# A change to a kernel

A Trainium2 kernel in raw Bass. Each change is traced through the code before it is run; then its result is given, and at the end why.

## The inputs

From the reference program:

~~~python
kernel_name = 'mk_macaron_d1_jaxref_r8_386d3d'
_drawn_inputs = setup_inputs
def setup_inputs(seed: int=0):
    np.random.seed(seed)
    _w = jnp.asarray
    def _L0_attn_setup():
        import jax, jax.numpy as jnp
        import numpy as np
        HEADS = 16
        DIM_HEADS = 64
        NUM_BUCKETS = 32
        MAX_DISTANCE = 128
        def _relative_position_bucket(rel_pos, num_buckets=NUM_BUCKETS, max_distance=MAX_DISTANCE):
            n = jnp.maximum(-rel_pos, 0)
            max_exact = num_buckets // 2
            is_small = n < max_exact
            nf = jnp.maximum(n, 1).astype(jnp.float32)
            val_if_large = max_exact + (jnp.log(nf / max_exact) / np.log(max_distance / max_exact) * (num_buckets - max_exact)).astype(jnp.int32)
            val_if_large = jnp.minimum(val_if_large, num_buckets - 1)
            return jnp.where(is_small, n, val_if_large)
        key = jax.random.key(seed)
        ks = jax.random.split(key, 6)
        B, N, D = (2, 256, 128)
        inner = HEADS * DIM_HEADS
        x = jax.random.normal(ks[0], (B, N, D), dtype=jnp.float32)
        Wq = jax.random.normal(ks[1], (D, inner), dtype=jnp.float32) * 0.02
        Wkv = jax.random.normal(ks[2], (D, 2 * DIM_HEADS), dtype=jnp.float32) * 0.02
        Wout = jax.random.normal(ks[3], (inner, D), dtype=jnp.float32) * 0.02
        bout = jnp.zeros((D,), dtype=jnp.float32)
        rel_emb = jax.random.normal(ks[4], (NUM_BUCKETS, HEADS), dtype=jnp.float32) * 0.02
        return {'x': x, 'Wq': Wq, 'Wkv': Wkv, 'Wout': Wout, 'bout': bout, 'rel_emb': rel_emb}
    _L0_attn_in = _L0_attn_setup()
    def _L0_ffn_setup():
        import jax, jax.numpy as jnp
        import numpy as np
        E = 8
        K = 2
        D = 128
        key = jax.random.key(seed)
        k0, k1, k2, k3 = jax.random.split(key, 4)
        x = jax.random.normal(k0, (2, 256, D), dtype=jnp.float32)
        gate_w = jax.random.normal(k1, (D, E), dtype=jnp.float32) * 0.02
        fc_w = jax.random.normal(k2, (E, D, 4 * D), dtype=jnp.float32) * 0.02
        proj_w = jax.random.normal(k3, (E, 4 * D, D), dtype=jnp.float32) * 0.02
        return {'x': x, 'gate_w': gate_w, 'fc_w': fc_w, 'proj_w': proj_w}
    _L0_ffn_in = _L0_ffn_setup()
    _d = {'L0_attn_x': _L0_attn_in['x'], 'L0_attn_Wq': _L0_attn_in['Wq'], 'L0_attn_Wkv': _L0_attn_in['Wkv'], 'L0_attn_Wout': _L0_attn_in['Wout'], 'L0_attn_bout': _L0_attn_in['bout'], 'L0_attn_rel_emb': _L0_attn_in['rel_emb'], 'L0_ffn_gate_w': _L0_ffn_in['gate_w'], 'L0_ffn_fc_w': _L0_ffn_in['fc_w'], 'L0_ffn_proj_w': _L0_ffn_in['proj_w']}
    _x0 = _d['L0_attn_x']
    _d['L0_attn_x'] = jax.random.normal(jax.random.fold_in(jax.random.key(seed), 1), (8, 512, 128), dtype=_x0.dtype)
    del _x0
    return _d
def setup_inputs(seed=0):
    import zlib
    import numpy as np
    out = dict(_drawn_inputs(seed))
    spreads = {'L0_attn_bout': (0.0, 0.1)}
    factors = {'L0_attn_Wq': 8.0, 'L0_attn_Wkv': 3.43, 'L0_attn_Wout': 3.478, 'L0_attn_rel_emb': 8.0}
    for name, (base, spread) in spreads.items():
        noise = np.random.default_rng([zlib.crc32(name.encode()), seed]).standard_normal(out[name].shape)
        drawn = base * np.exp(spread * noise) if base else spread * noise
        out[name] = jnp.asarray(drawn.astype(out[name].dtype))
    for name, factor in factors.items():
        out[name] = (out[name] * factor).astype(out[name].dtype)
    return out
~~~

## The kernel

This version passes the check below. Parts that the changes do not touch are left out, as marked.

~~~python
from contextlib import ExitStack
import math
import numpy as np
import concourse.bass as bass
from concourse import mybir
P = 128
D = 128
BATCH, SEQ = 8, 512
TILES = BATCH * SEQ // P
E, TOPK, F = 8, 2, 512
FC = F // P
ETILES = TILES * TOPK + E
PAIRS = TILES * TOPK
H, DH = 16, 64
HG, NG = 4, 4
QT = SEQ // P
BUCKETS, MAX_DISTANCE = 32, 128
RING = 3
EPS = 1e-5
MASKED = -3.0e38
LAG_AV = 2.0
LAG_Y = 0.9
LAG_R = 0.6
LEAD = 7.0
TAIL = 2.0
U_FIX = 0.0
S_FIX = 1.1
K_AT = -0.7
K_GAP = 1.4
Q_AT = -2.1
Q0_AT = 2.0
Q_GAP = 1.1
XT_AT = 1.1
LN_AT = 6.4
V_AT = -2.1
LATER = {("S", "act"): 0.6, ("T", "dve"): 1.15, ("T", "act"): 0.5, ("Y", "dve"): 0.3, ("S", "dve"): 0.1,
# ... lines 37 to 43 left out
ALU = mybir.AluOpType
ACT = mybir.ActivationFunctionType
AX = mybir.AxisListType.X
ds = bass.ds
def bucket(n):
    exact = BUCKETS // 2
    if n < exact:
        return n
    large = exact + int(math.log(n / exact) / math.log(MAX_DISTANCE / exact) * (BUCKETS - exact))
    return min(large, BUCKETS - 1)
def bucket_runs():
    runs = []
    for n in range(SEQ):
        if runs and runs[-1][0] == bucket(n):
            runs[-1][2] = n + 1
        else:
            runs.append([bucket(n), n, n + 1])
    return runs
def build(nc, x, Wq, Wkv, Wout, bout, rel_emb, gate_w, fc_w, proj_w, out):
    ctx = ExitStack()
    with ctx:
        def sb(name, shape, dt=F32):
            return ctx.enter_context(nc.sbuf_tensor(name, shape, dt))
        def sem(name):
            return ctx.enter_context(nc.semaphore(name))
        xn_dram = [nc.dram_tensor(f"xn_dram{r}", [TILES * P, D], F32).ap() for r in range(2)]
        y2_dram = [nc.dram_tensor(f"y2_dram{r}", [TILES * P * TOPK, D], F32).ap() for r in range(2)]
        ROW = SEQ + P
        bias_dram = nc.dram_tensor("bias_dram", [H, P, ROW], F32).ap()
        x_sb = sb("x_sb", [P, TILES, D])
        ident = sb("ident", [P, P])
        ones_bf = sb("ones_bf", [P, P], BF16)
        before = sb("before", [P, P], BF16)
# ... lines 77 to 79 left out
        rev8 = sb("rev8", [P, E])
        tile_start = sb("tile_start", [P, ETILES])
        gate_sb = sb("gate_sb", [P, E])
        w1_sb = sb("w1_sb", [P, E, F])
        w2_sb = sb("w2_sb", [P, E, FC, D])
        wqs = sb("wqs", [P, 2, H * DH], F32R)
# ... lines 86 to 99 left out
        with ffn:
            def fb(name, shape, dt=F32):
                return ffn.enter_context(nc.sbuf_tensor(name, shape, dt))
            yo = fb("yo", [P, 4, D])
            xngT = fb("xngT", [P, 2, 4 * P])
            lg = fb("lg", [P, TILES, E])
# ... lines 106 to 119 left out
            posf = fb("posf", [P, 2, PAIRS])
            tilef = fb("tilef", [P, PAIRS])
            in_tile = fb("in_tile", [P, PAIRS, P], BF16)
            which = fb("which", [P, PAIRS, 2, ETILES], BF16)
            inv = fb("inv", [P, 2, ETILES])
            invt = fb("invt", [P, 2, ETILES])
            sidx = fb("sidx", [P, ETILES], I32)
            gidx = fb("gidx", [P, ETILES], I32)
            etf = fb("etf", [P, ETILES])
            etile = fb("etile", [P, ETILES], I32)
            wtmp = fb("wtmp", [P, 2, TILES])
            xr = fb("xr", [P, 4, D])
            xrT = fb("xrT", [P, 2, P])
            hg = fb("hg", [P, 2, F])
            ecmp = hg[:].rearrange("p a f -> p (a f)")[:, 0:ETILES * E].rearrange("p (t e) -> p t e", e=E)
            hT = fb("hT", [P, 2, F])
            xn = in_tile[:].bitcast(F32).rearrange("p a b -> p (a b)").rearrange("p (t d) -> p t d", d=D)
            yc = in_tile[:].bitcast(F32).rearrange("p a b -> p (a b)").rearrange(
                "p (u q d) -> p u q d", u=4, q=4)
            rawq = which[:, 0:28, :, :].bitcast(F32).rearrange("p a b c -> p (a b c)")[:, 0:H * DH]
            rawkv = xr[:, 0, :]
            embT = fb("embT", [H, BUCKETS])
            brow = hg[0:H, :, :].rearrange("p a f -> p (a f)")[:, 0:SEQ + P]
        att = ExitStack()
        with att:
            def ab(name, shape, dt=F32):
                return att.enter_context(nc.sbuf_tensor(name, shape, dt))
            xa = ab("xa", [P, QT, D])
# ... lines 148 to 159 left out
        bank = [ctx.enter_context(nc.psum_tensor(f"bank{i}", [P, 512], F32)) for i in range(8)]
# ... lines 161 to 174 left out
        lg_diff, lg_exp, hot_done, prefix_ps, onehot_done, inv_ps, route_done = (
            sem(n) for n in ("lg_diff", "lg_exp", "hot_done", "prefix_ps", "onehot_done", "inv_ps", "route_done"))
        xrT_ps, xrT_done, up_ps, gelu_done, hT_ps, hT_done, y_ps, yo_done = (
            sem(n) for n in ("xrT_ps", "xrT_done", "up_ps", "gelu_done", "hT_ps", "hT_done", "y_ps", "yo_done"))
        y2_in = [sem(f"y2_in{i}") for i in range(4)]
        out_done = sem("out_done")
        comb1, combined = sem("comb1"), sem("combined")
        weights_done, pool_comb, pool_combined = sem("weights_done"), sem("pool_comb"), sem("pool_combined")
        xa_done, misc_ps, misc_hi, misc_free, proj_ps, proj_done, s_ps, s_done, exp_done, rsum_done, norm_done = (
            sem(n) for n in ("xa_done", "misc_ps", "misc_hi", "misc_free", "proj_ps", "proj_done", "s_ps", "s_done", "exp_done",
                             "rsum_done", "norm_done"))
        pt_ps, ph_done, pl_done, av_ps, bout_done, ot_done = (
            sem(n) for n in ("pt_ps", "ph_done", "pl_done", "av_ps", "bout_done", "ot_done"))
        block = ctx.enter_context(nc.Block())
        LAST = ETILES + 6
        def landed(r, k):
            return (r * ETILES // 4 + k // 4 + 1) * 16
        carriers = {}
        def apart(eng):
            eng.reg_alu(carriers[eng], carriers[eng], 1, op=ALU.bitwise_and)
        def carrier(eng):
            carriers[eng] = eng.alloc_register("carrier")
            eng.reg_mov(carriers[eng], 1)
        def carried(eng):
            eng.wait_ge(const_done, carriers[eng])
        def on(k, lag):
            return 0 <= k - lag < ETILES
        def attention_plan():
            span = [U_FIX + t + 1 for t in range(QT)]
            group = sum(span)
            start = [n // QT * group + sum(span[:n % QT]) for n in range(NG * QT)]
            period = NG * group + TAIL
            plan = [(V_AT, ("V", 0))]
            for n, at in enumerate(start):
                t = n % QT
                for jj in range(t + 1):
                    when = at + jj * span[t] / (t + 1)
                    plan.append((when, ("T", n, jj)))
                    plan.append((when + LAG_AV, ("AV", n, jj)))
                plan.append((when + LAG_AV + 0.01, ("O", n)))
                plan.append((when + LAG_AV + LAG_Y, ("Y", n)))
            def lead(at, task):
                plan.append((at + period, (task[0], 1) + task[2:]) if at < 0 else (at, task))
            lead(2 * group - LEAD + LN_AT - period, ("LN", 0))
            lead(3 * group - LEAD + XT_AT - period, ("xT", 0))
            for g in range(NG):
                for c in range(2):
                    at = g * group - LEAD + Q_AT + Q_GAP * c if g else 3 * group - LEAD + Q0_AT + Q_GAP * c - period
                    lead(at, ("Q", 0, g, c))
            lead(-LEAD + K_AT, ("K", 0))
            weight = [S_FIX + (t + 1) for t in range(QT)]
            for g in range(NG):
                a, z = g * group - LEAD + (K_GAP if g == 0 else 0), (g + 1) * group - LEAD
                for t in range(QT):
                    for h in range(HG):
                        done = sum(weight[:t]) + weight[t] * (h + 0.5) / HG
                        lead(a + (z - a) * done / sum(weight), ("S", 0, g * QT + t, h))
                    lead(a + (z - a) * sum(weight[:t + 1]) / sum(weight) + LAG_R, ("R", 0, g * QT + t))
            return sorted(plan, key=lambda x: x[0])
        def prologue_plan(plan):
            ahead = [x for _, x in plan if x[0] in AHEAD and x[1] == 1]
            return [(float(i), (x[0], 0) + x[2:]) for i, x in enumerate(ahead)]
        AHEAD = ("LN", "xT", "K", "Q", "S", "R")
        PLAN = attention_plan()
        FIRST = prologue_plan(PLAN)
        FINAL = [x for x in PLAN if not (x[1][0] in AHEAD and x[1][1] == 1)]
        USERS = ("xT", "K", "V", "Q")
        HIGHS = {"xT": 1, "K": 1, "V": 1, "Q": 2}
        def tally(plan):
            m = hi = 0
            out = []
            for _, x in plan:
                out.append((m, hi))
                if x[0] in USERS:
                    m, hi = m + 1, hi + HIGHS[x[0]]
            return out, m, hi
        TALLY, NM, NHI = tally(PLAN)
        _, PRE, PREHI = tally(FIRST)
        NS = NG * QT * HG
        NU = NG * QT
        NB = NG * QT * (QT + 1) // 2
        def walk(plan, b, engine):
            counts, _, _ = tally(plan)
            order = sorted(range(len(plan)), key=lambda i: plan[i][0] + LATER.get((plan[i][1][0], engine), 0.0))
            for i in order:
                m, hi = counts[i]
                yield plan[i][1], (m if plan is FIRST else b * NM + (PRE + m)), (hi if plan is FIRST else b * NHI + (PREHI + hi))
        def place_of(plan, b, task):
            m = tally(plan)[0][[x for _, x in plan].index(task)][0] + 1
            return m if plan is FIRST else b * NM + (PRE + m)
        FRONTS = 3
        FRONT_BANK = [bank[0], bank[1], bank[7]]
        PT_BANK = [bank[2], bank[3], bank[4]]
        OT_BANK = [bank[5], bank[6]]
        def fronts(plan):
            return [x for _, x in plan if x[0] in USERS + ("S",)]
        assert len(fronts(PLAN)) % FRONTS == 0
        assert all(x[:2] == ("S", 1) for x in fronts(PLAN)[-FRONTS:])
        def front_bank(plan, task):
            turn = fronts(plan).index(task)
            return FRONT_BANK[(turn - len(fronts(plan)) if plan is FIRST else turn) % FRONTS]
        def front_free(plan, b, task):
            turn = fronts(plan).index(task) - FRONTS
            if turn < 0 and plan is FIRST:
                return None
            kind, nb, *rest = fronts(plan)[turn] if turn >= 0 else ("S", 0, *fronts(PLAN)[turn][2:])
            if kind == "S":
                return s_done, (b + nb) * NS + (HG * rest[0] + rest[1] + 1)
            return misc_free, place_of(plan, b, (kind, nb, *rest))
        def attention(eng, run):
            run(FIRST, 0)
            with eng.Fori(0, BATCH - 1) as b:
                run(PLAN, b)
            run(FINAL, BATCH - 1)
        def blk(n, jj):
            g, t = divmod(n, QT)
            return g * (QT * (QT + 1) // 2) + t * (t + 1) // 2 + jj
        @block.sync
        def _(sp):
# ... lines 294 to 296 left out
            for i in range(1, 4):
                sp.dma_start(x_sb[:, 8 * i:8 * i + 8, :], xt[:, 8 * i:8 * i + 8, :]).then_inc(x_in[i], 16)
            sp.dma_start(w1_sb[:], fc_w.rearrange("e d f -> d e f")).then_inc(w1_in, 16)
            sp.dma_start(w2_sb[:], proj_w.rearrange("e (c p) d -> p e c d", p=P)).then_inc(w2_in, 16)
            def bias_sp():
                sp.wait_ge(brow_done, 1)
                sp.dma_start(bias_dram, brow.unsqueeze(1).to_broadcast([H, P, ROW])).then_inc(brow_out, 16)
                sp.wait_ge(brow_out, 16)
                src = bass.AP(tensor=bias_dram.tensor, offset=bias_dram.offset + P - 1,
                              ap=[[ROW - 1, P], [P * ROW, H], [1, SEQ]])
                sp.dma_start(bias_tab[:], src).then_inc(bias_in, 16)
            def ffn_sp(r):
                xd = xn_dram[r].rearrange("(t p) d -> p t d", p=P)
                with sp.Fori(0, TILES // 8) as i:
                    sp.wait_ge(xn_done, i * 8 + (r * TILES + 8))
                    sp.dma_start(xd[:, ds(i * 8, 8), :], xn[:, ds(i * 8, 8), :]).then_inc(xn_out, 16)
                if r == 0:
                    bias_sp()
                for s in range(4):
                    sp.wait_ge(scattered[s], 4 * ETILES * (r + 1))
                yd = y2_dram[r].rearrange("(t p k) d -> p t (k d)", p=P, k=TOPK)
                for gi in range(4):
# ... lines 319 to 336 left out
        def _(gp):
            g = nc.gpsimd
            g.memset(ident[:], 0.0).then_inc(const_done, 1)
            g.memset(before[:], 1.0).then_inc(const_done, 1)
            g.memset(ones_bf[:], 1.0).then_inc(const_done, 1)
            gp.wait_ge(const_done, 3)
            g.affine_select(out=ident[:], in_=ident[:], compare_op=ALU.not_equal, fill=1.0,
                            base=0, pattern=[[-1, P]], channel_multiplier=1).then_inc(const_done, 1)
            g.affine_select(out=before[:], in_=before[:], compare_op=ALU.is_gt, fill=0.0,
# ... lines 346 to 350 left out
            g.iota(rev8[:], pattern=[[-1, E]], base=E, channel_multiplier=0, **iota).then_inc(const_done, 1)
            g.iota(tile_start[:], pattern=[[P, ETILES]], base=0, channel_multiplier=0, **iota).then_inc(const_done, 1)
            g.memset(eps_t[:], EPS).then_inc(const_done, 1)
            g.memset(scan[:, :, 0:17, :], 0.0).then_inc(const_done, 1)
# ... lines 355 to 368 left out
            def ffn_pool(r):
                k0 = r * ETILES
                if r:
                    gp.wait_ge(proj_done, BATCH * NU)
                    g.memset(scan[:, :, 0:17, :], 0.0).then_inc(const_done, 1)
                    g.memset(escan[:, :, 0:5], 0.0).then_inc(const_done, 1)
                for c in range(TOPK):
                    own = slice(c * TILES, (c + 1) * TILES)
                    gp.wait_ge(tiles_done, TOPK * r + c + 1)
                    g.tensor_tensor(out=which[:, own, 1, :], in0=which[:, own, 0, :],
                                    in1=tile_val[:, own].unsqueeze(2).to_broadcast([P, TILES, ETILES]),
                                    op=ALU.mult).then_inc(pool_onehot, 1)
                gp.wait_ge(xn_out, 64 * (r + 1))
                gp.wait_ge(route_done, r + 1)
                for k in range(LAST):
                    if on(k, 0):
                        if k >= 4:
                            gp.wait_ge(xrT_ps, k0 + k - 3)
                        g.indirect_dma_start(out=xr[:, k % 4, :], out_offset=None, in_=xn_dram[r],
                                             in_offset=bass.IndirectOffsetOnAxis(ap=gidx[:, k:k + 1], axis=0),
                                             ).then_inc(gathered[k % 4], 16)
                    if on(k, 6):
                        n = k - 6
                        gp.wait_ge(yo_done, k0 + n + 1)
                        g.indirect_dma_start(out=y2_dram[r], in_=yo[:, n % 4, :], in_offset=None,
                                             out_offset=bass.IndirectOffsetOnAxis(ap=sidx[:, n:n + 1], axis=0),
                                             bounds_check=TILES * P * TOPK - 1, oob_is_err=False).then_inc(scattered[n % 4], 16)
                gp.wait_ge(weights_done, r + 1)
                for i in range(TILES // 16):
                    own = slice(i * 16 + 12, i * 16 + 16)
                    gp.wait_ge(y2_in[3], (i + r * (TILES // 16) + 1) * 16)
                    for c, w in ((0, gw1), (1, gw2)):
                        part = yc[:, 3, :, c * D:(c + 1) * D]
                        g.tensor_tensor(out=part, in0=part, in1=w[:, own].unsqueeze(2).to_broadcast([P, 4, D]),
                                        op=ALU.mult).then_inc(pool_comb, 1)
# ... lines 404 to 408 left out
            def attention_pool(plan, b):
                for task, _, _ in walk(plan, b, "pool"):
                    if task[0] == "LN":
                        gp.wait_ge(xa_done, (b + (task[1] + 1)) * QT)
                        xb = x_sb[:, ds((b + task[1]) * QT, QT), :]
                        g.tensor_tensor(out=xb, in0=xb, in1=bout_sb[:].unsqueeze(1).to_broadcast([P, QT, D]),
                                        op=ALU.add).then_inc(bout_done, 1)
# ... lines 416 to 424 left out
        def _(act):
            a = nc.scalar
            def ln_act(r):
                act.wait_ge(const_done, 13)
                act.wait_ge(ln_var, r + 1)
                a.activation(lnt[:, 3, :], lnt[:, 2, :], ACT.Ln, bias=eps_t[:, 0:1]).then_inc(ln_ln, 1)
                act.wait_ge(ln_ln, 2 * r + 1)
                a.activation(lnt[:, 4, :], lnt[:, 3, :], ACT.Exp, scale=-0.5).then_inc(ln_ln, 1)
            def ffn_act(r):
                ln_act(2 * r)
                with act.Fori(0, TILES // 8) as i:
                    for u in range(2):
                        act.wait_ge(xnT_ps, r * (TILES // 4) + i * 2 + (u + 1))
                        a.activation(xngT[:, u, :], bank[u][:], ACT.Copy).then_inc(xnT_sb, 1)
                if r == 0:
                    act.wait_ge(wa_in, 96)
                    a.activation(wqs[:, 0, :], rawq, ACT.Copy).then_inc(split_hi, 1)
                    a.activation(wks[:, 0, 0:DH], rawkv[:, 0:DH], ACT.Copy).then_inc(split_hi, 1)
                    a.activation(wks[:, 0, DH:P], rawkv[:, 0:DH], ACT.Copy).then_inc(split_hi, 1)
                    a.activation(wvs[:, 0, :], rawkv[:, DH:P], ACT.Copy).then_inc(split_hi, 1)
                act.wait_ge(lg_diff, r + 1)
                a.activation(wtmp[:, 1, :], wtmp[:, 0, :], ACT.Exp).then_inc(lg_exp, 1)
                k0 = r * ETILES
                for k in range(LAST):
                    if on(k, 2):
                        n = k - 2
                        act.wait_ge(xrT_ps, k0 + n + 1)
                        if n >= 2:
                            act.wait_ge(up_ps, k0 + n - 1)
                        a.activation(xrT[:, n % 2, :], bank[n % 2][:, 0:P], ACT.Copy).then_inc(xrT_done, 1)
                    if on(k, 3):
                        n = k - 3
                        act.wait_ge(up_ps, k0 + n + 1)
                        if n >= 2:
                            act.wait_ge(hT_ps, k0 + n - 1)
                        a.activation(hg[:, n % 2, :], bank[2 + n % 2][:], ACT.Gelu).then_inc(gelu_done, 1)
            def attention_act(plan, b):
                for task, m, hi in walk(plan, b, "act"):
                    kind = task[0]
                    if kind in USERS:
                        front = front_bank(plan, task)
                    if kind in ("xT", "K", "V"):
                        act.wait_ge(misc_ps, m + 1)
                        dst = {"xT": xTh[:], "K": kst[:, 0, :], "V": vst[:, :, 0:DH]}[kind]
                        src = front[:, 0:QT * DH].rearrange("p (t d) -> p t d", d=DH) if kind == "V" else front[:]
                        a.activation(dst, src, ACT.Copy).then_inc(misc_hi, 1)
                    elif kind == "Q":
                        _, _, g, c = task
                        act.wait_ge(misc_ps, m + 1)
                        for o in range(2):
                            a.activation(qst[0:DH, g % 2, 2 * c + o, :], front[DH * o:DH * o + DH, :], ACT.Copy,
                                         scale=DH ** -0.5).then_inc(misc_hi, 1)
                    elif kind == "S":
                        _, nb, n, h = task
                        w = (n % QT + 1) * P
                        act.wait_ge(s_done, (b + nb) * NS + (HG * n + h + 1))
                        a.activation(prob[n % QT][:, h, :], prob[n % QT][:, h, :], ACT.Exp, scale=-1.0,
                                     bias=negmax[:, (HG * n + h) % 8:(HG * n + h) % 8 + 1],
                                     accum_out=lsum[:, n % 4, h:h + 1]).then_inc(exp_done, 1)
                    elif kind == "T":
                        _, n, jj = task
                        i = blk(n, jj)
                        act.wait_ge(pt_ps, b * NB + (i + 1))
                        if i >= RING:
                            act.wait_ge(av_ps, b * NB + (i - RING + 1))
                        a.activation(ph[:, i % RING, :], PT_BANK[i % 3][:], ACT.Copy).then_inc(ph_done, 1)
                    elif kind == "O":
                        n = task[1]
                        act.wait_ge(av_ps, b * NB + (blk(n, n % QT) + 1))
                        if n >= 2:
                            act.wait_ge(proj_ps, b * NU + (n - 1))
                        a.activation(ot[:, n % 2, :], OT_BANK[n % 2][:], ACT.Copy).then_inc(ot_done, 1)
            ffn_act(0)
            ln_act(1)
            attention(act, attention_act)
            ffn_act(1)
        @block.vector
        def _(dve):
            v = nc.vector
            carrier(dve)
            def step_done(ins):
                vstep[0] += 1
                ins.then_inc(dstep, 1)
                dve.wait_ge(dstep, vstep[0])
            def async_done(ins):
                vstep[0] += 1
                ins.then_inc(dstep, 1)
            def waited():
                dve.wait_ge(dstep, vstep[0])
            def tile_stats(t):
                v.bn_stats(out=stats[:, ds(t, 1), :].rearrange("p a s -> p (a s)"),
                           in_=x_sb[:, ds(t, 1), :].rearrange("p a d -> p (a d)")).then_inc(dstep, 1)
            def layer_norm_stats(r):
                if r < 2:
# ... lines 519 to 541 left out
            def bias_row():
                dve.wait_ge(wa_in, 96)
                async_done(v.memset(brow[:, SEQ:], MASKED))
                for k, n0, n1 in bucket_runs():
                    async_done(v.tensor_scalar(brow[:, SEQ - n1:SEQ - n0], embT[:, k:k + 1].to_broadcast([H, n1 - n0]),
                                               DH ** 0.5, None, ALU.mult))
                waited()
                v.engine_nop().then_inc(brow_done, 1)
            def routing(r):
# ... lines 551 to 607 left out
                for own in choices:
                    v.tensor_tensor(which[:, own, 0, :], tile_start[:].unsqueeze(1).to_broadcast([P, TILES, ETILES]),
                                    tilef[:, own].unsqueeze(2).to_broadcast([P, TILES, ETILES]),
                                    ALU.is_equal).then_inc(tiles_done, 1)
                for c, own in enumerate(choices):
# ... lines 613 to 618 left out
                if r == 0:
                    dve.wait_ge(brow_out, 16)
                step_done(v.tensor_tensor(ecmp, tile_start[:].unsqueeze(2).to_broadcast([P, ETILES, E]),
                                          ends[:].unsqueeze(1).to_broadcast([P, ETILES, E]), ALU.is_ge))
                step_done(v.tensor_reduce(out=etf[:], in_=ecmp[:, :, 0:E - 1], op=ALU.add, axis=AX))
                async_done(v.tensor_copy(etile[:], etf[:]))
                dve.wait_ge(lg_exp, r + 1)
                step_done(v.tensor_scalar(wtmp[:, 0, :], wtmp[:, 1, :], 2.0, 2.0, ALU.mult, ALU.add))
# ... lines 627 to 629 left out
                dve.wait_ge(inv_ps, r + 1)
                step_done(v.tensor_copy(inv[:].rearrange("p a b -> p (a b)"), bank[5][:, 0:2 * ETILES]))
                step_done(v.scalar_tensor_tensor(out=invt[:, 0, :], in0=inv[:, 1, :], scalar=2.0 * P, in1=inv[:, 0, :],
                                                 op0=ALU.mult, op1=ALU.add))
# ... lines 634 to 641 left out
            def ffn_dve(r):
                layer_norm_stats(2 * r)
                if r == 0:
                    dve.wait_ge(const_done, 13)
                with dve.Fori(0, TILES // 8) as i:
                    for u in range(8):
                        t = i * 8 + u
                        v.tensor_scalar(xn[:, ds(t, 1), :].rearrange("p a d -> p (a d)"),
                                        x_sb[:, ds(t, 1), :].rearrange("p a d -> p (a d)"),
                                        mean[:, ds(t, 1)], rstd[:, ds(t, 1)], ALU.subtract, ALU.mult).then_inc(xn_done, 1)
                if r == 0:
                    bias_row()
                routing(r)
                k0 = r * ETILES
                for k in range(LAST):
                    if on(k, 4):
                        n = k - 4
                        dve.wait_ge(hT_ps, k0 + n + 1)
                        if n >= 2:
                            dve.wait_ge(y_ps, k0 + n - 1)
                        v.tensor_copy(hT[:, n % 2, :], bank[4 + n % 2][:]).then_inc(hT_done, 1)
                    if on(k, 5):
                        n = k - 5
                        dve.wait_ge(y_ps, k0 + n + 1)
                        if n >= 4:
                            dve.wait_ge(scattered[n % 4], landed(r, n - 4))
                        v.tensor_copy(yo[:, n % 4, :], bank[6 + n % 2][:, 0:D]).then_inc(yo_done, 1)
                with dve.Fori(0, TILES // 16) as i:
                    for u in range(3):
                        dve.wait_ge(y2_in[u], (i + (r * (TILES // 16) + 1)) * 16)
                        for c, w in ((0, gw1), (1, gw2)):
                            for q in range(4):
                                t = i * 16 + (u * 4 + q)
                                xt = x_sb[:, ds(t, 1), :].rearrange("p a d -> p (a d)")
                                v.scalar_tensor_tensor(out=xt, in0=yc[:, u, q, c * D:(c + 1) * D], scalar=w[:, ds(t, 1)],
                                                       in1=xt, op0=ALU.mult, op1=ALU.add).then_inc(comb1 if c == 0 else combined, 1)
                            if c == 0:
                                dve.wait_ge(comb1, i * 12 + (r * (TILES * 3 // 4) + (u + 1) * 4))
            def attention_dve(plan, b):
                project_and_score(plan, b)
                if plan is not FIRST:
                    dve.wait_ge(proj_done, (b + 1) * NU)
                    for q in range(QT):
                        tile_stats(b * QT + q)
            def project_and_score(plan, b):
                for task, m, hi in walk(plan, b, "dve"):
# ... lines 688 to 690 left out
                    if kind == "LN":
                        for q in range(QT):
                            t = (b + task[1]) * QT + q
                            v.tensor_scalar(xa[:, q, :], x_sb[:, ds(t, 1), :].rearrange("p a d -> p (a d)"),
                                            mean[:, ds(t, 1)], rstd[:, ds(t, 1)], ALU.subtract, ALU.mult).then_inc(xa_done, 1)
                    elif kind in ("xT", "K", "V"):
                        dve.wait_ge(misc_hi, hi + 1)
# ... lines 698 to 701 left out
                    elif kind == "Q":
                        _, _, g, c = task
                        for o in range(2):
                            dve.wait_ge(misc_hi, hi + (o + 1))
                            ins = v.scalar_tensor_tensor(out=qst[DH:P, g % 2, 2 * c + o, :], in0=front[DH * o:DH * o + DH, :],
                                                         scalar=DH ** -0.5, in1=qst[0:DH, g % 2, 2 * c + o, :].bitcast(F32),
                                                         op0=ALU.mult, op1=ALU.subtract)
                        ins.then_inc(misc_free, 1)
                    elif kind == "Y":
                        n = task[1]
# ... lines 712 to 714 left out
                        else:
                            dve.wait_ge(proj_done, b * NU + (n - QT + 1))
                        xt = x_sb[:, ds(b * QT + n % QT, 1), :].rearrange("p a d -> p (a d)")
                        v.tensor_tensor(xt, xt, OT_BANK[n % 2][:, 0:D], ALU.add).then_inc(proj_done, 1)
                    elif kind == "S":
# ... lines 720 to 746 left out
            attention(dve, attention_dve)
            dve.wait_ge(proj_done, BATCH * NU)
            ffn_dve(1)
        @block.tensor
        def _(pe):
            t_ = nc.tensor
            pe.wait_ge(const_done, 13)
            pe.wait_ge(small_in, 16)
            def three(dst, hi, lo, mh, ml, first=True, last=True):
                t_.matmul(dst, hi, mh, start=first, stop=False)
                t_.matmul(dst, hi, ml, start=False, stop=False)
                return t_.matmul(dst, lo, mh, start=False, stop=last)
            expert = [pe.alloc_register(f"expert{i}") for i in range(4)]
            def expert_of(s):
                return pe.snap(expert[s % 4], min_val=0, max_val=E - 1)
            def ffn_pe(r):
                g0 = r * (TILES // 4)
                def transposes(gi, u):
                    pe.wait_ge(xn_done, r * TILES + gi * 4 + 4)
                    for q in range(4):
                        ins = t_.transpose(bank[u][:, q * P:(q + 1) * P], xn[:, gi * 4 + q, :], ident[:])
                    ins.then_inc(xnT_ps, 1)
                def logits(gi, u):
                    pe.wait_ge(xnT_sb, g0 + gi + 1)
                    for q in range(4):
                        t_.matmul(bank[2][:, (gi * 4 + q) * E:(gi * 4 + q + 1) * E], xngT[:, u, q * P:(q + 1) * P], gate_sb[:],
                                  start=True, stop=True).then_inc(logit_ps, 1)
                groups = TILES // 4
# ... lines 775 to 780 left out
                hot = ohb[:].rearrange("p t e -> p (t e)")
                t_.matmul(bank[3][:, 0:TILES * E], ones_bf[:], hot, start=True, stop=True)
                t_.matmul(bank[4][:, 0:TILES * E], before[:], hot, start=True, stop=True).then_inc(prefix_ps, 1)
                for c in range(PAIRS):
                    if c % TILES == 0:
                        pe.wait_ge(onehot_done, TOPK * r + c // TILES + 1)
                    ins = t_.matmul(bank[5][:, 0:2 * ETILES], in_tile[:, c, :], which[:, c, :, :].rearrange("p a b -> p (a b)"),
                                    start=(c == 0), stop=(c == PAIRS - 1))
                ins.then_inc(inv_ps, 1)
                pe.wait_ge(route_done, r + 1)
                if r == 0:
                    pe.wait_ge(w1_in, 16)
                    pe.wait_ge(w2_in, 16)
                k0 = r * ETILES
                for k in range(LAST):
                    if on(k, 2):
                        n = k - 2
                        pe.reg_load(expert[n % 4], etile[0:1, n:n + 1])
                        pe.wait_ge(gathered[n % 4], landed(r, n))
                        if n >= 2:
                            pe.wait_ge(xrT_done, k0 + n - 1)
                        t_.transpose(bank[n % 2][:, 0:P], xr[:, n % 4, :], ident[:]).then_inc(xrT_ps, 1)
                    if on(k, 3):
                        n = k - 3
                        e = expert_of(n)
                        pe.wait_ge(xrT_done, k0 + n + 1)
                        if n >= 2:
                            pe.wait_ge(gelu_done, k0 + n - 1)
                        t_.matmul(bank[2 + n % 2][:], xrT[:, n % 2, :], w1_sb[:, ds(e, 1), :].rearrange("p a f -> p (a f)"),
                                  start=True, stop=True).then_inc(up_ps, 1)
                    if on(k, 4):
                        n = k - 4
                        pe.wait_ge(gelu_done, k0 + n + 1)
                        if n >= 2:
                            pe.wait_ge(hT_done, k0 + n - 1)
                        for c in range(FC):
                            ins = t_.transpose(bank[4 + n % 2][:, c * P:(c + 1) * P], hg[:, n % 2, c * P:(c + 1) * P], ident[:])
                        ins.then_inc(hT_ps, 1)
                    if on(k, 5):
                        n = k - 5
                        e = expert_of(n)
                        pe.wait_ge(hT_done, k0 + n + 1)
                        if n >= 2:
                            pe.wait_ge(yo_done, k0 + n - 1)
                        for c in range(FC):
                            ins = t_.matmul(bank[6 + n % 2][:, 0:D], hT[:, n % 2, c * P:(c + 1) * P],
                                            w2_sb[:, ds(e, 1), c, :].rearrange("p a d -> p (a d)"),
                                            start=(c == 0), stop=(c == FC - 1))
                        ins.then_inc(y_ps, 1)
            def attention_pe(plan, b):
                for task, m, _ in walk(plan, b, "pe"):
                    kind = task[0]
                    if kind == "xT":
                        pe.wait_ge(xa_done, (b + (task[1] + 1)) * QT)
                    if kind in USERS + ("S",):
                        front = front_bank(plan, task)
                        free = front_free(plan, b, task)
                        if free:
# ... lines 839 to 841 left out
                    if kind == "xT":
                        for q in range(QT):
                            ins = t_.transpose(front[:, q * P:(q + 1) * P], xa[:, q, :], ident[:])
                    elif kind == "K":
                        ins = three(front[:], wks[:, 0, :], wks[:, 1, :], xTh[:], xTl[:])
                    elif kind == "V":
                        for q in range(QT):
                            c = slice(q * P, (q + 1) * P)
                            ins = three(front[:, q * DH:(q + 1) * DH], xTh[:, c], xTl[:, c], wvs[:, 0, :], wvs[:, 1, :])
                    elif kind == "Q":
                        _, _, g, c = task
                        c = slice((2 * g + c) * P, (2 * g + c + 1) * P)
                        ins = three(front[:], wqs[:, 0, c], wqs[:, 1, c], xTh[:], xTl[:])
                    elif kind == "Y":
                        n = task[1]
                        pe.wait_ge(ot_done, b * NU + (n + 1))
                        for h in range(HG):
                            ins = t_.matmul(OT_BANK[n % 2][:, 0:D], ot[:, n % 2, h * P:(h + 1) * P], wo_sb[:, HG * (n // QT) + h, :],
                                            start=(h == 0), stop=(h == HG - 1))
                        ins.then_inc(proj_ps, 1)
                    if kind in USERS:
                        ins.then_inc(misc_ps, 1)
                    elif kind == "S":
                        _, nb, n, h = task
# ... lines 866 to 872 left out
                        q = qst[:, g % 2, h, t * P:(t + 1) * P]
                        t_.matmul(front[:, 0:w], q, kst[:, 0, 0:w], start=True, stop=False)
                        t_.matmul(front[:, 0:w], q, kst[:, 1, 0:w], start=False, stop=True).then_inc(s_ps, 1)
                    elif kind == "T":
                        _, n, jj = task
# ... lines 878 to 882 left out
                        for h in range(HG):
                            ins = t_.transpose(PT_BANK[i % 3][:, h * P:(h + 1) * P], prob[n % QT][:, h, jj * P:(jj + 1) * P], ident[:])
                        ins.then_inc(pt_ps, 1)
                    elif kind == "AV":
                        _, n, jj = task
# ... lines 888 to 894 left out
                        pe.wait_ge(pl_done, b * NB + (i + 1))
                        t_.matmul(OT_BANK[n % 2][:], vst[:, jj, :], pl[:, i % RING, :], start=False, stop=(jj == n % QT)).then_inc(av_ps, 1)
            ffn_pe(0)
            pe.wait_ge(wa_in, 96)
            attention(pe, attention_pe)
            ffn_pe(1)
_INS = ["L0_attn_x", "L0_attn_Wq", "L0_attn_Wkv", "L0_attn_Wout", "L0_attn_bout", "L0_attn_rel_emb",
        "L0_ffn_gate_w", "L0_ffn_fc_w", "L0_ffn_proj_w"]
def kernel(**inputs):
# ... lines 904 to 907 left out
    for name in _INS:
        a = np.ascontiguousarray(inputs[name])
        arrays[name] = a
        args.append(nc.dram_tensor(name, a.shape, mybir.dt.from_np(a.dtype), kind="ExternalInput").ap())
    args.append(nc.dram_tensor("out", (BATCH, SEQ, D), F32, kind="ExternalOutput").ap())
# ... lines 913 to 916 left out
~~~

## The check

Each version is built for the chip and then run in the instruction-level simulator with its race detector on. The run must end, and the outputs must be finite and agree with the reference within bounds. A version can fail by a data race, a semaphore race, a deadlock, NaN or inf, wrong values, a read of memory that it has not written, or a refusal by the build. The simulator fills memory that was never written with NaN and refuses most reads of bytes that still belong to an earlier tile.

## Change 1, to the kernel above

~~~diff
--- before.py
+++ after.py
@@ -129,10 +129,10 @@
             etile = fb("etile", [P, ETILES], I32)
             wtmp = fb("wtmp", [P, 2, TILES])
             xr = fb("xr", [P, 4, D])
-            xrT = fb("xrT", [P, 2, P])
-            hg = fb("hg", [P, 2, F])
+            xrT = fb("xrT", [P, 3, P])
+            hg = fb("hg", [P, 3, F])
             ecmp = hg[:].rearrange("p a f -> p (a f)")[:, 0:ETILES * E].rearrange("p (t e) -> p t e", e=E)
-            hT = fb("hT", [P, 2, F])
+            hT = fb("hT", [P, 3, F])
             xn = in_tile[:].bitcast(F32).rearrange("p a b -> p (a b)").rearrange("p (t d) -> p t d", d=D)
             yc = in_tile[:].bitcast(F32).rearrange("p a b -> p (a b)").rearrange(
                 "p (u q d) -> p u q d", u=4, q=4)
@@ -186,7 +186,7 @@
         pt_ps, ph_done, pl_done, av_ps, bout_done, ot_done = (
             sem(n) for n in ("pt_ps", "ph_done", "pl_done", "av_ps", "bout_done", "ot_done"))
         block = ctx.enter_context(nc.Block())
-        LAST = ETILES + 6
+        LAST = ETILES + 10
         def landed(r, k):
             return (r * ETILES // 4 + k // 4 + 1) * 16
         carriers = {}
@@ -197,6 +197,10 @@
             eng.reg_mov(carriers[eng], 1)
         def carried(eng):
             eng.wait_ge(const_done, carriers[eng])
+        XR_SLOT = [bank[0][:, q * P:(q + 1) * P] for q in range(4)]
+        Y_SLOT = [bank[1][:, q * P:(q + 1) * P] for q in range(4)]
+        UP_BANK = [bank[2], bank[3], bank[4]]
+        HT_BANK = [bank[5], bank[6], bank[7]]
         def on(k, lag):
             return 0 <= k - lag < ETILES
         def attention_plan():
@@ -387,8 +391,8 @@
                         g.indirect_dma_start(out=xr[:, k % 4, :], out_offset=None, in_=xn_dram[r],
                                              in_offset=bass.IndirectOffsetOnAxis(ap=gidx[:, k:k + 1], axis=0),
                                              ).then_inc(gathered[k % 4], 16)
-                    if on(k, 6):
-                        n = k - 6
+                    if on(k, 10):
+                        n = k - 10
                         gp.wait_ge(yo_done, k0 + n + 1)
                         g.indirect_dma_start(out=y2_dram[r], in_=yo[:, n % 4, :], in_offset=None,
                                              out_offset=bass.IndirectOffsetOnAxis(ap=sidx[:, n:n + 1], axis=0),
@@ -449,15 +453,15 @@
                     if on(k, 2):
                         n = k - 2
                         act.wait_ge(xrT_ps, k0 + n + 1)
-                        if n >= 2:
-                            act.wait_ge(up_ps, k0 + n - 1)
-                        a.activation(xrT[:, n % 2, :], bank[n % 2][:, 0:P], ACT.Copy).then_inc(xrT_done, 1)
-                    if on(k, 3):
-                        n = k - 3
+                        if n >= 3:
+                            act.wait_ge(up_ps, k0 + n - 2)
+                        a.activation(xrT[:, n % 3, :], XR_SLOT[n % 4], ACT.Copy).then_inc(xrT_done, 1)
+                    if on(k, 4):
+                        n = k - 4
                         act.wait_ge(up_ps, k0 + n + 1)
-                        if n >= 2:
-                            act.wait_ge(hT_ps, k0 + n - 1)
-                        a.activation(hg[:, n % 2, :], bank[2 + n % 2][:], ACT.Gelu).then_inc(gelu_done, 1)
+                        if n >= 3:
+                            act.wait_ge(hT_ps, k0 + n - 2)
+                        a.activation(hg[:, n % 3, :], UP_BANK[n % 3][:], ACT.Gelu).then_inc(gelu_done, 1)
             def attention_act(plan, b):
                 for task, m, hi in walk(plan, b, "act"):
                     kind = task[0]
@@ -654,18 +658,18 @@
                 routing(r)
                 k0 = r * ETILES
                 for k in range(LAST):
-                    if on(k, 4):
-                        n = k - 4
+                    if on(k, 6):
+                        n = k - 6
                         dve.wait_ge(hT_ps, k0 + n + 1)
-                        if n >= 2:
-                            dve.wait_ge(y_ps, k0 + n - 1)
-                        v.tensor_copy(hT[:, n % 2, :], bank[4 + n % 2][:]).then_inc(hT_done, 1)
-                    if on(k, 5):
-                        n = k - 5
+                        if n >= 3:
+                            dve.wait_ge(y_ps, k0 + n - 2)
+                        v.tensor_copy(hT[:, n % 3, :], HT_BANK[n % 3][:]).then_inc(hT_done, 1)
+                    if on(k, 8):
+                        n = k - 8
                         dve.wait_ge(y_ps, k0 + n + 1)
                         if n >= 4:
                             dve.wait_ge(scattered[n % 4], landed(r, n - 4))
-                        v.tensor_copy(yo[:, n % 4, :], bank[6 + n % 2][:, 0:D]).then_inc(yo_done, 1)
+                        v.tensor_copy(yo[:, n % 4, :], Y_SLOT[n % 4]).then_inc(yo_done, 1)
                 with dve.Fori(0, TILES // 16) as i:
                     for u in range(3):
                         dve.wait_ge(y2_in[u], (i + (r * (TILES // 16) + 1)) * 16)
@@ -756,9 +760,9 @@
                 t_.matmul(dst, hi, mh, start=first, stop=False)
                 t_.matmul(dst, hi, ml, start=False, stop=False)
                 return t_.matmul(dst, lo, mh, start=False, stop=last)
-            expert = [pe.alloc_register(f"expert{i}") for i in range(4)]
+            expert = [pe.alloc_register(f"expert{i}") for i in range(8)]
             def expert_of(s):
-                return pe.snap(expert[s % 4], min_val=0, max_val=E - 1)
+                return pe.snap(expert[s % 8], min_val=0, max_val=E - 1)
             def ffn_pe(r):
                 g0 = r * (TILES // 4)
                 def transposes(gi, u):
@@ -795,35 +799,35 @@
                 for k in range(LAST):
                     if on(k, 2):
                         n = k - 2
-                        pe.reg_load(expert[n % 4], etile[0:1, n:n + 1])
+                        pe.reg_load(expert[n % 8], etile[0:1, n:n + 1])
                         pe.wait_ge(gathered[n % 4], landed(r, n))
-                        if n >= 2:
-                            pe.wait_ge(xrT_done, k0 + n - 1)
-                        t_.transpose(bank[n % 2][:, 0:P], xr[:, n % 4, :], ident[:]).then_inc(xrT_ps, 1)
-                    if on(k, 3):
-                        n = k - 3
+                        if n >= 4:
+                            pe.wait_ge(xrT_done, k0 + n - 3)
+                        t_.transpose(XR_SLOT[n % 4], xr[:, n % 4, :], ident[:]).then_inc(xrT_ps, 1)
+                    if on(k, 4):
+                        n = k - 4
                         e = expert_of(n)
                         pe.wait_ge(xrT_done, k0 + n + 1)
-                        if n >= 2:
-                            pe.wait_ge(gelu_done, k0 + n - 1)
-                        t_.matmul(bank[2 + n % 2][:], xrT[:, n % 2, :], w1_sb[:, ds(e, 1), :].rearrange("p a f -> p (a f)"),
+                        if n >= 3:
+                            pe.wait_ge(gelu_done, k0 + n - 2)
+                        t_.matmul(UP_BANK[n % 3][:], xrT[:, n % 3, :], w1_sb[:, ds(e, 1), :].rearrange("p a f -> p (a f)"),
                                   start=True, stop=True).then_inc(up_ps, 1)
-                    if on(k, 4):
-                        n = k - 4
+                    if on(k, 6):
+                        n = k - 6
                         pe.wait_ge(gelu_done, k0 + n + 1)
-                        if n >= 2:
-                            pe.wait_ge(hT_done, k0 + n - 1)
+                        if n >= 3:
+                            pe.wait_ge(hT_done, k0 + n - 2)
                         for c in range(FC):
-                            ins = t_.transpose(bank[4 + n % 2][:, c * P:(c + 1) * P], hg[:, n % 2, c * P:(c + 1) * P], ident[:])
+                            ins = t_.transpose(HT_BANK[n % 3][:, c * P:(c + 1) * P], hg[:, n % 3, c * P:(c + 1) * P], ident[:])
                         ins.then_inc(hT_ps, 1)
-                    if on(k, 5):
-                        n = k - 5
+                    if on(k, 8):
+                        n = k - 8
                         e = expert_of(n)
                         pe.wait_ge(hT_done, k0 + n + 1)
-                        if n >= 2:
-                            pe.wait_ge(yo_done, k0 + n - 1)
+                        if n >= 4:
+                            pe.wait_ge(yo_done, k0 + n - 3)
                         for c in range(FC):
-                            ins = t_.matmul(bank[6 + n % 2][:, 0:D], hT[:, n % 2, c * P:(c + 1) * P],
+                            ins = t_.matmul(Y_SLOT[n % 4], hT[:, n % 3, c * P:(c + 1) * P],
                                             w2_sb[:, ds(e, 1), c, :].rearrange("p a d -> p (a d)"),
                                             start=(c == 0), stop=(c == FC - 1))
                         ins.then_inc(y_ps, 1)
~~~

### Trace

1. The diff, hunk by hunk:
   - SBUF: `xrT` 2→3 slots (+512 B per partition), `hg` 2→3 (+2048 B), `hT` 2→3 (+2048 B). `ecmp` and `brow` are views of `hg`.
   - `LAST = ETILES + 10`, so 72 + 10 = 82 trips.
   - New names: `XR_SLOT` (four 128-column slots of bank 0), `Y_SLOT` (four slots of bank 1), `UP_BANK` (2, 3, 4), `HT_BANK` (5, 6, 7).
   - Pool: scatter lag 6→10.
   - ACT: copy at lag 2, reading `XR_SLOT[n % 4]`; Gelu at lag 4, reading `UP_BANK[n % 3]`; waits n-2 from n >= 3.
   - DVE: hT copy at lag 6, yo copy at lag 8, reading `Y_SLOT[n % 4]`.
   - PE: eight expert registers; lags 2, 4, 6, 8; waits `xrT_done` n-3, `gelu_done` n-2, `hT_done` n-2, `yo_done` n-3.

2. Space and views. Growth is 4608 B per partition; the full list of tensors is partly left out, so the total cannot be formed. `ecmp` takes 72*8 = 576 of 1536 columns. `brow` takes 640 of 1536, on partitions 0 to 15. Both fit, and both are finished before `route_done` on DVE: `brow_out` is waited for in `routing`, and `ecmp` is reduced under `step_done`. PE passes `route_done` before its first transpose, so Gelu writes `hg` later.

3. Do the three-deep SBUF rings close?
   - `xrT`: ACT copy n=3 refills slot 0 after `up_ps >= k0 + 1`, which is matmul 0 finished. At n=40 it needs k0+38, which is matmul 37, the slot's last reader.
   - `hg`: Gelu 3 waits `hT_ps >= k0 + 1`, transposes 0 finished.
   - `hT`: DVE copy 3 waits `y_ps >= k0 + 1`, product 0 finished.
   - At n=71 each waits for 69 completions, covering n=68. The increments sit on the consuming instructions, so all three are closed.

4. Do the whole-bank PSUM rings close? Up n=3 writes bank 2 after `gelu_done >= k0 + 1`, Gelu 0's read. hT n=3 writes bank 5 after `hT_done >= k0 + 1`, DVE's read 0. Each bank has one tile in it until its reader finishes, so no two engines are in one of these banks together.

5. Can the expert registers be overwritten early? Expert n is loaded at k = n+2 and last used at k = n+8. At that trip the load is for n+6, register (n+6) % 8, different from n % 8. The next load of the same register is at k = n+10. Closed.

6. Can the longer lags lock the engines? Pool trip k waits for transpose k-4, done in PE trip k-2. By then PE has also had to do y for k-11 in trip k-3, which needs yo of k-15, and that needs scatter k-19, issued in Pool trip k-9. Pool's scatter k-10 needs y k-10, which PE does in trip k-2 and which requires gather k-4, already issued. ACT copy k-2 waits for up k-5, done in PE trip k-1. All dependencies point to earlier work. The last scatter is n=71 at k=81, inside 82 trips. No cycle.

7. Reuse across phases. Banks 0 to 7 served the router earlier: bank 5 is copied to `inv` under `step_done` before the routing ends, and ACT's bank 0/1 copies precede the logits that routing consumes. After the expert loop, DVE ends its yo copies before the combine and the attention; PE's first `xT` waits for `xa_done`, a later DVE increment. Closed on the printed lines.

8. Does the single-bank `Y_SLOT` break accumulation? Product n uses `start=(c == 0)`, which clears the written bits of all of bank 1 on the written quadrants, but not the data. The four matmuls of one n are issued consecutively, with no other group open in bank 1. Earlier slots hold finished data, so their values survive. Closed as a value fault.

9. Are the slots of bank 0 safe by bytes? Transpose n=4 rewrites slot 0 after `xrT_done >= k0 + 1`, ACT's copy 0. At n=40, k0+37 covers copy 36, the same slot. Byte overlap is closed.

10. Is bank 0 safe as a bank? All four slots occupy the same 2 KiB bank and all four quadrants. The Trainium skill's PSUM page states that TensorE and ScalarE or VectorE may not be in one bank and quadrant at once even at disjoint columns: the hardware does not arbitrate, it raises a collision, and readers get wrong data. So what orders transpose n against ACT's copy n-1?
    - Start: at k=2 PE transposes n=0 into columns 0-127 and raises `xrT_ps` to k0+1. ACT then runs `a.activation(xrT[:, n % 3, :], XR_SLOT[n % 4], ACT.Copy)` on those columns.
    - At k=3 PE does `reg_load`, waits only `gathered[1]`, skips the `xrT_done` wait because n=1 < 4, and writes columns 128-255 of bank 0. No other stage is on at k=3, as the up stage starts at k=4. Nothing orders this write against ACT's copy 0.
    - Gathers 0 to 3 are issued without an `xrT_ps` wait, so `gathered[1]` may already be full.
    - Middle, n=40 (k=42): its own wait covers copies 0 to 36. In trip k=41 up n=37 waited `xrT_done >= k0 + 38`, which covers copy 37. Copies 38 and 39 remain unordered with the write to slot 0.
    - Last, n=71: copies 69 and 70 are likewise unordered.
    The old code alternated `bank[n % 2]` and waited for copy n-2, so writer and reader never shared a bank.

11. Is bank 1 the same? y n=1 needs `hT_done >= k0 + 2` and has no `yo_done` wait below n=4. DVE's yo copy 0 sits at k=8, after hT n=2 in program order, whereas hT n=1 is at k=7. So `hT_done` of k0+2 says nothing about yo 0, and PE may write columns 128-255 while DVE reads columns 0-127. In the middle, y n=40 waits `yo_done >= k0 + 37` and hT 40 at DVE trip 46, after yo 37 in trip 45. Copies 38 and 39 are open. The same defect occurs against VectorE.

12. Operand legality. The slots are 128 fp32 columns inside one bank, the transpose output is fp32, and the readers are ACT and DVE, which may read PSUM. Neither Pool nor a DMA touches a PSUM slot. No fault here.

13. Weighing. The rings, registers, trip counts and waits hold byte by byte, and no lock appears. What remains is that four-slot packing puts PE's write and another engine's read in one bank with no semaphore between them, first at transpose n=1 against ACT's copy of n=0, and again in bank 1. Byte-disjointness does not excuse it under the bank rule. The residual doubt is that the detector may report only accesses that actually coincide in simulated time; bank 0's loosely paced first trips make coincidence plausible. The forecast is a PSUM bank conflict, met first in bank 0.

Verdict before the run: it fails with a data race (chance of passing: 24 in 100).

### Result

The version failed with a data race.

~~~text
PsumBankConflict: PSUM bank conflict (core 0): PE WRITE(bank0) and the earlier Activation READ(bank0) both use PSUM bank 0, partitions 0-31, and nothing orders them: the earlier instruction is Activation instruction #16 and engine PE is only synchronized with Activation instructions through #15.
Prior Instruction I-1534 : ACT Activation wait:S[xrT_ps]>=1 out=[dt.float32@xrT_set:[[384, 128], [1, 128]]] in=[dt.float32@bank0_set:[[512, 128], [1, 128]], 0, 1, 0] func=ActivationFunctionType.Copy  update:S[xrT_done]++1
Current Instruction I-6835 :  PE Matmult wait:S[gathered1]>=16 out=[dt.float32@bank0_set+128:[[512, 128], [1, 128]]] in=[dt.float32@ident_set:[[128, 128], [1, 128]], dt.float32@xr_set+128:[[512, 128], [1, 128]]] start_tensor_calc=True stop_tensor_calc=True is_transpose=True tile_size=(128, 128) tile_position=(0, 0)  update:S[xrT_ps]++1
~~~

## Trying a fix

Step 10 found this: the PE write at `bank0_set+128` is transpose n=1, and Activation #16 is the copy of n=0, beyond the synchronized #15. Transposes must wait for copy n-1; step 11's bank 1 products likewise need yo copy n-1. Whole-bank rings leave no spare bank.

~~~diff
--- before.py
+++ after.py
@@ -802,6 +802,6 @@
                         pe.reg_load(expert[n % 8], etile[0:1, n:n + 1])
                         pe.wait_ge(gathered[n % 4], landed(r, n))
-                        if n >= 4:
-                            pe.wait_ge(xrT_done, k0 + n - 3)
+                        if n >= 1:
+                            pe.wait_ge(xrT_done, k0 + n)
                         t_.transpose(XR_SLOT[n % 4], xr[:, n % 4, :], ident[:]).then_inc(xrT_ps, 1)
                     if on(k, 4):
@@ -825,6 +825,6 @@
                         e = expert_of(n)
                         pe.wait_ge(hT_done, k0 + n + 1)
-                        if n >= 4:
-                            pe.wait_ge(yo_done, k0 + n - 3)
+                        if n >= 1:
+                            pe.wait_ge(yo_done, k0 + n)
                         for c in range(FC):
                             ins = t_.matmul(Y_SLOT[n % 4], hT[:, n % 3, c * P:(c + 1) * P],
~~~

Each write into bank 0 or 1 now follows the previous slot's read. In PE trip k the waits need ACT copy k-3 and yo copy k-9, both from trip k-1 of their engines and fed by PE trips up to k-1, so no cycle appears. Lags and three-deep rings stay. The remaining risk is a second fault hidden by the early stop, chiefly the enlarged SBUF buffers against left-out attention tensors. Chance of passing: 86 in 100.

The patched version passed the check.

The run confirms that the patched version passes, though it was not run on a chip; the bank 1 wait was not tested without the bank 0 wait. Both waits cure the missing order and add none that one shared bank can spare. Given up is the overlap of a slot's write with the previous slot's read; the longer lags and the three-deep rings remain.

## Why change 1 failed

The Trainium skill's PSUM page gives the rule: TensorE and a reading engine must be kept apart by bank and quadrant, not by address. Before the change, `bank[n % 2]` and `bank[6 + n % 2]`, each with a wait for the read of tile n-2, protected both stages. A chip is exposed to harm: by that page the hardware does not arbitrate, raises `PSUM_COLLISION`, and colliding readers mostly get wrong data.

The trace in hindsight. The forecast was right about the kind of failure and its first place. Step 10 decided it, and its counts hold. Step 7 says "Closed on the printed lines", yet the readers of banks 2 to 4 inside `routing` are not printed, so that closure is incomplete. Step 7 also says that banks 0 to 7 served the router, but the printed lines show it using banks 0 to 5 only. Step 13's doubt is settled for bank 0: the message objects that "nothing orders them". The second pair, in step 11, follows from the code; no run reported it by itself, and the patched version mends both pairs together.

To carry over. When a change packs several ring slots into one PSUM bank, check that each TensorE write is ordered, before or after, against every access by another engine to any slot in that bank and quadrant, not just against the readers of its own columns.
